# A change to a kernel

A Trainium2 kernel in raw Bass. Each change is traced through the code before it is run; then its result is given, and at the end why.

## The inputs

From the reference program:

~~~python
kernel_name = 'mk_conv_attn_hybrid_d4_conv_nhwc256_r2_5c16b1'
~~~

The reference program's inputs, by name, type and shape:

~~~text
x: float32 [1, 32, 32, 128]
L0_conv_qkv_w: float32 [384, 128]
L0_conv_qkv_b: float32 [384]
L0_conv_proj_w: float32 [128, 128]
L0_conv_proj_b: float32 [128]
L0_conv_rpb: float32 [8, 13, 13]
L1_conv_wq_proj: float32 [128, 128]
L1_conv_bq_proj: float32 [128]
L1_conv_wk_proj: float32 [128, 128]
L1_conv_bk_proj: float32 [128]
L1_conv_wv_proj: float32 [128, 128]
L1_conv_bv_proj: float32 [128]
L1_conv_wq_a: float32 [128, 128]
L1_conv_bq_a: float32 [128]
L1_conv_wk_a: float32 [128, 128]
L1_conv_bk_a: float32 [128]
L1_conv_wv_a: float32 [128, 128]
L1_conv_bv_a: float32 [128]
L1_conv_wo_a: float32 [128, 128]
L1_conv_bo_a: float32 [128]
L1_conv_conv_w: float32 [5, 5, 128, 128]
L1_conv_conv_b: float32 [128]
L1_conv_ln1_g: float32 [128]
L1_conv_ln1_b: float32 [128]
L1_conv_ln2_g: float32 [128]
L1_conv_ln2_b: float32 [128]
L2_attn_Wqkv: float32 [128, 384]
L2_attn_Wproj: float32 [128, 128]
L2_attn_bproj: float32 [128]
L2_ffn_Wr: float32 [128, 8]
L2_ffn_br: float32 [8]
L2_ffn_ln_g: float32 [8, 128]
L2_ffn_ln_b: float32 [8, 128]
L2_ffn_W1: float32 [8, 128, 512]
L2_ffn_b1: float32 [8, 512]
L2_ffn_W2: float32 [8, 512, 128]
L2_ffn_b2: float32 [8, 128]
L3_attn_W_q: float32 [128, 64]
L3_attn_W_k: float32 [128, 64]
L3_attn_W_v: float32 [128, 64]
L3_attn_W_o: float32 [64, 128]
L3_attn_b_o: float32 [128]
L3_ffn_gate_w: float32 [128, 8]
L3_ffn_gate_b: float32 [8]
L3_ffn_w1: float32 [8, 128, 512]
L3_ffn_b1: float32 [8, 512]
L3_ffn_w2: float32 [8, 512, 128]
L3_ffn_b2: float32 [8, 128]
~~~

## The kernel

This version passes the check below. Parts that the changes do not touch are left out, as marked.

~~~python
from contextlib import ExitStack
import concourse.bass as bass
from concourse import mybir
P = 128
IMG = 32
T = IMG * IMG // P
N = T * P
HALF = 512
F32 = mybir.dt.float32
F32R = mybir.dt.float32r
U32 = mybir.dt.uint32
U8 = mybir.dt.uint8
# ... lines 13 to 32 left out
U = 64
# ... lines 34 to 53 left out
ROWVEC = ["L0_conv_v_b", "L1_conv_bv_a", "L1_conv_bo_a", "L1_conv_ln1_g", "L1_conv_ln1_b", "L1_conv_ln2_g",
          "L1_conv_ln2_b", "L2_attn_bproj", "L3_attn_b_o"]
NROW = len(ROWVEC) * P + 2 * E
PASSES = ((0, 0), (0, 1), (1, 0))
NORMS = ["ln1", "ln2", "na", "nb", "nn", "nc", "nd"]
KINDS = {
    "turned_ps": [("x1t_ps", 2), ("n1t_ps", 2), ("gt_ps", 2), ("nb_tps", 2),
                  ("nn_tps", 2), ("nd_tps", 2)],
    "product_ps": [("l1_qp_ps", 2), ("l1_kp_ps", 2),
                   ("l1_vp_ps", 2), ("conv_ps", 2)],
    "values_ps": [("n0_v_ps", 2), ("l1_v_ps", 2)],
    "act_copied": [ ("l1_qp", 2),
# ... lines 66 to 72 stand in the diff
    "stack_ps": [("n0_st_ps", 16), ("n1_st_ps", 16)],
    "stack_parts": [("n0_x", 16), ("n1_x", 16)],
    "stack_rounded": [("n0_xh", 16), ("n1_xh", 16)],
    "stacked": [("n0_st", 16), ("n1_st", 16)],
# ... lines 77 to 98 left out
for _suffix in ("q_ps", "k_ps", "v_ps", "q", "k", "v"):
    KINDS["attention_" + _suffix] = [(f"{x}_{_suffix}", 2) for x in ("n2", "n3")]
# ... lines 101 to 110 left out
def build(nc, A, out):
    with ExitStack() as ctx:
# ... lines 113 to 118 left out
        def S(name):
            name = PLACE.get(name, (name, 0))[0]
            if name not in sems:
                sems[name] = ctx.enter_context(nc.semaphore(name))
            return sems[name]
        def at(name, k):
            return S(name), PLACE.get(name, (name, 0))[1] + k
        ps = ctx.enter_context(nc.psum_tensor("ps", [P, 8, HALF], F32))
# ... lines 127 to 140 left out
        rows = sb("rows", [P, NROW])
# ... lines 142 to 148 left out
        w3q = late[:, 4 * P:4 * P + 3 * U].rearrange("p (a u) -> p a u", a=3)
# ... lines 150 to 169 left out
        bK = tabs[:, 2 * N:3 * N].rearrange("p (t c) -> p t c", t=T)
# ... lines 171 to 173 left out
        xT = sb("xT", [P, N])
        nT = sb("nT", [P, N])
# ... lines 176 to 178 left out
        bT = sb("bT", [P, N])
# ... lines 180 to 183 left out
        aK = sb("aK", [P, T, P])
# ... lines 185 to 212 left out
        loc = sb("loc", [P, 2, T])
        sloc = sb("sloc", [T, 8])
        top8 = sb("top8", [T, 8])
        topi = sb("topi", [T, 8], U32)
# ... lines 217 to 224 left out
        before = sb("before", [P, T, E])
# ... lines 226 to 253 left out
        def row(name):
            k = ROWVEC.index(name) * P
            return rows[:, k:k + P]
# ... lines 257 to 259 left out
        def halves(t):
            return t[:, 0:HALF], t[:, HALF:N]
# ... lines 262 to 278 left out
        def _(sp):
            sp.dma_start(xT[:, :], A["xT"]).then_inc(S("x_in"), 16)
# ... lines 281 to 283 left out
            sp.dma_start(rows[:, :], A["rows"].partition_broadcast(P)).then_inc(S("row_in"), 16)
# ... lines 285 to 299 left out
            for i in range(2):
                sp.wait_ge(*at(f"y_ready_{i}", 1))
                sp.dma_start(out_v[:, 4 * i:4 * i + 4, :], aK[:, 4 * i:4 * i + 4, :]).then_inc(S("y_out"), 16)
            sp.wait_ge(*at("y_out", 2 * 16))
        @block.gpsimd
        def _(pool):
# ... lines 306 to 356 left out
            for layer, name in enumerate(("n0_q_b", "n1_q_b")):
                k = VEC[name][0]
                pool.tensor_scalar(qbias[:, layer, :], vcols[:, k:k + 4], HD8 ** -0.5, 0.0,
                                   ALU.mult, ALU.add).then_inc(S("q_bias"), 1)
# ... lines 361 to 380 left out
            def split_stacks(name):
                for t in range(T):
                    if t == 0:
                        pool.wait_ge(*at(f"{name}_st", 16))
                    if name == "n1" and t == T - 1:
# ... lines 386 to 388 left out
                    pool.tensor_tensor(qr[:, t % 2, :, :].rearrange("p (g a) n -> p g a n", a=2),
                                       qst[:, :, P * t:P * t + P].unsqueeze(2).broadcast_to([P, 4, 2, P]),
                                       mask2[:, :].unsqueeze(1).unsqueeze(3).broadcast_to([P, 4, 2, P]),
                                       ALU.mult).then_inc(S(f"{name}_qm"), 1)
                    pool.wait_ge(*at(f"{name}_qm", t + 1))
# ... lines 394 to 410 stand in the diff
                                       src[:, P * t:P * t + P].unsqueeze(1).broadcast_to([P, nh, P]),
                                       mask[:, :].unsqueeze(2).broadcast_to([P, nh, P]),
# ... lines 413 to 422 left out
            pool.memset(vaug1[:, :, U:U + 1], 1.0).then_inc(S("ones_cols"), 1)
# ... lines 424 to 427 left out
            for i in range(2):
                pool.tensor_tensor(kvpad[:, 2 + 16 * i:18 + 16 * i, 2:2 + IMG],
                                   halves(bT)[i].rearrange("p (r w) -> p r w", w=IMG),
                                   halves(cT)[i].rearrange("p (r w) -> p r w", w=IMG),
                                   ALU.add).then_inc(S("kvpad_ready"), 1)
            round_parts("n1")
# ... lines 434 to 454 stand in the diff
                    pool.wait_ge(*at("fw_in", 32))
                if e >= 2:
# ... lines 457 to 462 left out
            for e in range(E):
                dst = (bT, cT)[e % 2]
# ... lines 465 to 468 left out
                pool.tensor_scalar(dst[:, :], nT[:, :], col("L2_ffn_ln_g", e), col("L2_ffn_ln_b", e),
                                   ALU.mult, ALU.add).then_inc(S("m2_xe"), 1)
# ... lines 471 to 480 left out
            for t in range(0, T, 4):
                v = aK[:, t:t + 4, :]
                pool.wait_ge(*at("nc_norm", t + 4))
                link(pool.tensor_tensor(v, v, row("L3_attn_b_o").unsqueeze(1).broadcast_to([P, 4, P]), ALU.add))
                pool.tensor_tensor(v, v, bK[:, t:t + 4, :], ALU.add).then_inc(S("xb3_ready"), 1)
# ... lines 486 to 488 left out
            pool.tensor_tensor(xpart[:, 1, :, :], bK[:, :, :], xpart[:, 0, :, :].bitcast(F32), ALU.subtract).then_inc(S("x_low"), 1)
            pool.wait_ge(*at("m3_slot", 1))
            pool.tensor_tensor(slotd, ident[:, :].unsqueeze(1).broadcast_to([P, T, P]),
                               slot[:, :].unsqueeze(2).broadcast_to([P, T, P]), ALU.mult).then_inc(S("slot_diagonal"), 1)
            pool.wait_ge(*at("y_clean", 1))
            pool.tensor_tensor(aK[:, 0:4, :], aK[:, 0:4, :], cK[:, 0:4, :], ALU.add).then_inc(S("y_ready_0"), 1)
        @block.scalar
        def _(act):
# ... lines 497 to 504 left out
            def turned_half(dst, bank, ready, done, i, rows=P):
                act.wait_ge(*at(ready, i + 1))
                act.activation(halves(dst)[i][0:rows], ps[0:rows, bank + i, :], ACT.Copy).then_inc(S(done), 1)
# ... lines 508 to 519 left out
            def evac_pT(name, m, w):
# ... lines 521 to 523 left out
                act.activation(pT[:, m % 8, 0:w], ps[:, 4 + m % 2, 0:w], ACT.Copy).then_inc(S(f"{name}_pta"), 1)
            def o_copy(name, t, bank, rows=P):
                act.wait_ge(*at(f"{name}_ot", t + 1))
                act.activation(oT[0:rows, P * t:P * t + P], ps[0:rows, bank, 0:P], ACT.Copy).then_inc(S(f"{name}_oT"), 1)
            def output_steps(name, s):
                t, r = divmod(s - O_COPY, NH8)
                if r == 0 and 0 <= t < T:
                    act.wait_ge(*at(f"{name}_pv", 2 * t + 2))
                    act.activation(vsb[:, :, :], ps[:, 6 + t % 2, 0:2 * P].rearrange("p (a n) -> p a n", a=2),
                                   ACT.Copy).then_inc(S(f"{name}_vc"), 1)
# ... lines 534 to 537 left out
            act.activation(convw_high[:, :, :], convw[:, :, :], ACT.Copy).then_inc(S("conv_w_high"), 1)
# ... lines 539 to 554 left out
            act.activation(kv_high[:, :], kvpad.rearrange("p r w -> p (r w)"), ACT.Copy).then_inc(S("kv_high"), 1)
            def conv_out(i):
                act.wait_ge(*at("conv_ps", i + 1))
                act.activation(halves(eT)[i], ps[:, 3, :], ACT.Identity, bias=col("L1_conv_conv_b")).then_inc(S("gT_ready"), 1)
# ... lines 559 to 571 left out
                output_steps("n1", s - N1_V)
# ... lines 573 to 575 left out
            for s in range(T + 6):
# ... lines 577 to 585 left out
                if 0 <= t < T:
# ... lines 587 to 589 left out
                    act.activation(pT[:, t % 4, :], ps[:, 2 + t % 2, :], ACT.Copy).then_inc(S("n2_pta"), 1)
# ... lines 591 to 593 left out
            def expert_layer(pre, func):
                def x_high(e):
                    if e >= 2:
                        act.wait_ge(*at("m2_fc1", 8 * (e - 1)))
                    act.activation(xpart2[:, e % 2, 0, :], nT[:, :], ACT.Identity, bias=col("L2_ffn_ln_b", e),
# ... lines 599 to 603 left out
                for e in range(E):
# ... lines 605 to 613 left out
                    if e == 0:
                        for i in range(2):
                            act.wait_ge(*at(f"{pre}_cwt_ps", i + 1))
                            act.activation(cwT[:, HALF * i:HALF * i + HALF], ps[0:E, 4 + i, :],
                                           ACT.Copy).then_inc(S(f"{pre}_cwT"), 1)
            evac2(oT, (0, 1), "nb_tps", "nb_T")
            evac2(nT, (2, 3), "nn_tps", "m2_xT")
# ... lines 621 to 627 stand in the diff
                    if s >= 2:
                        act.wait_ge(*at("n3_pt", 2 * (s - 1)))
                    act.activation(pS[:, 2 * (s % 2):2 * (s % 2) + 2, :], ps[:, 2 * (s % 2):2 * (s % 2) + 2, :], ACT.Exp,
                                   bias=nmx[:, s, 0:1]).then_inc(S("n3_p"), 1)
                if s >= 3:
                    o_copy("n3", s - 3, 6 + (s - 3) % 2, U)
                t = s - 1
                if 0 <= t < T:
# ... lines 636 to 638 left out
                    act.activation(pT[:, 2 * (t % 2) + 1, :], ps[:, 5, :], ACT.Copy).then_inc(S("n3_pta"), 1)
            evac2(nT, (0, 1), "nd_tps", "nd_T")
            act.activation(xpart[:, 0, :, :], bK[:, :, :], ACT.Copy).then_inc(S("x_high"), 1)
            router_exp("m3")
            act.wait_ge(*at("m3_gathered", T))
            for c in (0, 2):
                w = min(HALF, SLOTS - HALF * c)
                act.activation(xg[:, HALF * c:HALF * c + w], ps[:, c, 0:w], ACT.Copy).then_inc(S("m3_xg_act"), 1)
                if c == 0:
                    act.wait_ge(*at("slotrow_ps", 1))
                    act.activation(slotrow[:, :].rearrange("p (a n) -> p a n", a=2), ps[:, 6:8, :],
                                   ACT.Copy).then_inc(S("slotrow"), 1)
            def turned_high(g):
                act.wait_ge(*at("m3_turned_ps", g + 1))
                k0, k1 = TURNS[g]
                act.activation(ypart[:, 0, k0:k1, :], ps[:, 1 + g % 2, 0:P * (k1 - k0)].rearrange("p (k c) -> p k c", c=P),
                               ACT.Copy).then_inc(S("m3_high"), 1)
# ... lines 656 to 667 left out
            for i in range(2):
                act.wait_ge(*at("m3_combined", 15 + 5 * i))
                act.activation(halves(cT)[i], ps[:, 3 + i, :], ACT.Copy).then_inc(S("m3_outT"), 1)
        @block.tensor
        def _(pe):
            def mm(dst, lhsT, rhs, start=True, stop=True):
                return pe.matmul(dst, lhsT, rhs, start=start, stop=stop, skip_group_check=True)
            def turn4(bank, srcs, cols=P, rows=P):
                for j, src in enumerate(srcs):
                    ins = pe.transpose(ps[0:rows, bank, cols * j:cols * j + cols], src, ident[0:cols, 0:cols])
                return ins
            def product(ready, banks, w, src, rows=P):
                for i in range(2):
                    mm(ps[0:rows, banks[i], :], w, halves(src)[i]).then_inc(S(ready), 1)
            def values(ready, banks, src, w, n):
                for t in range(T):
                    ins = mm(ps[:, banks[t // 4], n * (t % 4):n * (t % 4) + n], src[:, P * t:P * t + P], w)
                    if t % 4 == 3:
                        ins.then_inc(S(ready), 1)
            def tokens_to_channels(ready, banks, src, norm):
                for i in range(2):
                    pe.wait_ge(*at(norm, 4 * i + 4))
                    turn4(banks[i], [src[:, 4 * i + j, :] for j in range(4)]).then_inc(S(ready), 1)
            def bias_columns(part):
# ... lines 692 to 696 left out
                for jj in range(16):
                    for r in range(ROWS):
                        ins = mm(ps[32 * r:32 * r + 32, 4 + jj // 4, 128 * (jj % 4):128 * (jj % 4) + NH8 * LR],
                                 shift[:, 16 * part + jj, :], rpbT[:, :, 3 - r:3 - r + LR])
                ins.then_inc(S("bias_ps"), 1)
            def group_average(i, bank):
# ... lines 703 to 705 left out
                mm(ps[:, bank, 0:2], gavg[:, :], ge[:, :]).then_inc(S("gn_avg"), 1)
# ... lines 707 to 709 left out
            pe.wait_ge(*at("g0_norm", 2))
            pe.wait_ge(*at("gn_read", 1))
            def stack_products(name, k_src, k_w, q_src, q_w):
# ... lines 713 to 718 stand in the diff
                        ins = mm(ps[32 * q:32 * q + 32, u % 4, :], w[:, 32 * g:32 * g + 32], halves(src)[i])
                    ins.then_inc(S(f"{name}_st_ps"), 1)
            stack_products("n0", nT, w0[:, 1, :], nT, w0[:, 0, :])
            bias_columns(1)
            pe.wait_ge(*at("n0_x", 16))
            values("n0_v_ps", (0, 1), nT, w0[:, 2, :], P)
# ... lines 725 to 728 left out
            def attention(name, scores, banks, s_free, t_lag, v_lag, srcs, values_of, every, project):
                for s in range(HEADS + v_lag + 17):
# ... lines 731 to 744 left out
                    if s < HEADS:
                        t, h = divmod(s, NH8)
                        if h == 0:
                            pe.wait_ge(*at(f"{name}_qm", t + 1))
                            if name == "n1":
# ... lines 750 to 753 left out
                        if name == "n1":
                            for i in range(2):
                                if 0 <= s - CONV_START[i] < 25:
                                    conv_tap(i, s - CONV_START[i])
                                if s == CONV_TURN[i]:
                                    pe.wait_ge(*at("gT_ready", i + 1))
                                    turn4(3, [halves(eT)[i][:, P * j:P * j + P] for j in range(4)]).then_inc(S("gt_ps"), 1)
# ... lines 761 to 766 stand in the diff
                    m = s - v_lag
                    if 0 <= m < HEADS and m % 4 == 3:
                        t, h = divmod(m - 3, NH8)
                        for i in range(4):
# ... lines 771 to 776 stand in the diff
                        for j, v in enumerate(vs):
                            for i in range(4):
                                k = (HD8 + 1) * (h + i)
                                ins = mm(ps[32 * i:32 * i + 32, 6 + t % 2, P * (h // 4):P * (h // 4) + P], v[:, k:k + 32],
                                         pT[:, (m - 3 + i) % 8, P * j:P * j + P], start=j == 0, stop=j == len(vs) - 1)
                        ins.then_inc(S(f"{name}_pv"), 1)
            def n0_scores(t, h, bank):
                return mm(bank[:, 0:P * (n0_hi(t) - n0_lo(t))], qr[:, t % 2, h, :], kr[:, h // 2, P * n0_lo(t):P * n0_hi(t)])
            attention("n0", n0_scores, N0_S, "n0_sr", N0_T, N0_V,
                      lambda m: [arena_s(m // NH8)[:, m % NH8, P * j:P * j + P] for j in range(n0_w(m) // P)],
                      lambda t: [vaug[:, k, :] for k in range(n0_lo(t), n0_hi(t))], N0_ACT,
                      lambda t, bank: mm(bank, w0[:, 3, :], oT[:, P * t:P * t + P]))
# ... lines 789 to 791 left out
            product("l1_qp_ps", (0, 1), w1[:, 0, :], nT)
            pe.wait_ge(*at("gn_read", 2))
            product("l1_kp_ps", (2, 3), w1[:, 1, :], nT)
            product("l1_vp_ps", (4, 5), w1[:, 2, :], nT)
# ... lines 796 to 811 stand in the diff
            def conv_tap(i, k):
                if k == 0 and i:
                    pe.wait_ge(*at("g_tok", 1))
                dy, dx = divmod(k, 5)
                for j, (a, b) in enumerate(PASSES):
                    ins = mm(ps[:, 3, :], convw_parts[a][:, k, :], kv_parts[b][:, 16 * i + dy:16 * i + dy + 16, dx:dx + IMG],
# ... lines 818 to 825 stand in the diff
                      lambda m: [pS8[:, m % 8, P * j:P * j + P] for j in range(KV)], lambda t: [vfil[:, t % 2, j, :] for j in range(KV)], N1_ACT,
                      lambda t, bank: mm(bank, oT[:, P * t:P * t + P], w1[:, 6, :]))
            def projections(name, norm, wq, wk, wv, rows):
                for i in range(2):
                    pe.wait_ge(*at(f"{norm}_norm", 4 * i + 4))
# ... lines 831 to 838 stand in the diff
            pe.wait_ge(*at("g_tok", 2))
            pe.wait_ge(*at("n1_add", T))
            pe.wait_ge(*at("late_in", 16))
            projections("n2", "na", w2a[:, 0:P], w2a[:, P:2 * P], w2a[:, 2 * P:3 * P], P)
# ... lines 843 to 845 left out
            for s in range(T + 6):
                if s < T:
# ... lines 848 to 850 left out
                    for h in range(NH4):
                        mm(ps[:, s % 2, P * h:P * h + P], qm[:, s % 2, h, :],
                           bT[:, P * s:P * s + P]).then_inc(S("n2_s"), 1)
# ... lines 854 to 860 left out
                if 0 <= t < T:
# ... lines 862 to 864 left out
                    turn4(2 + t % 2, [pS[:, t % 4, P * h:P * h + P] for h in range(NH4)]).then_inc(S("n2_pt"), 1)
# ... lines 866 to 874 left out
                if 0 <= t < T:
# ... lines 876 to 878 left out
                    mm(ps[:, 7, 0:P], oT[:, P * t:P * t + P], w2p[:, :]).then_inc(S("n2_proj"), 1)
# ... lines 880 to 886 left out
            def experts(pre, x_ready, w_ready):
# ... lines 888 to 910 left out
                for e in range(E):
                    x_ready(e)
                    w_ready(e, 0)
                    for c in range(2 * FC):
# ... lines 915 to 919 left out
                        for k, (a, b) in enumerate(PASSES):
                            ins = mm(ps[:, c % 4, :], wpart2[:, e % 2, a, P * (c // 2):P * (c // 2) + P],
                                     halves(xpart2[:, e % 2, b, :])[c % 2], start=k == 0, stop=k == 2)
# ... lines 923 to 932 left out
            tokens_to_channels("nb_tps", (0, 1), bK, "nb_norm")
# ... lines 934 to 940 left out
                for name in ("m2_x_high", "m2_x_low", "m2_w_high", "m2_w_low"):
                    pe.wait_ge(*at(name, e + 1))
# ... lines 943 to 949 stand in the diff
            for s in range(T + 4):
                if s < T:
                    if s >= 2:
                        pe.wait_ge(*at("n3_p", s - 1))
                    for i in range(2):
                        ins = mm(ps[:, 2 * (s % 2) + i, :], aT[0:U, P * s:P * s + P], bT[0:U, HALF * i:HALF * i + HALF])
                    ins.then_inc(S("n3_s"), 1)
                t = s - 2
                if 0 <= t < T:
# ... lines 959 to 962 left out
                    for k in range(T):
                        ins = mm(ps[:, 6 + t % 2, 0:U + 1], pT[:, 2 * (t % 2) + k // 4, P * (k % 4):P * (k % 4) + P],
# ... lines 965 to 967 left out
                if 0 <= t < T:
                    pe.wait_ge(*at("n3_o", t + 1))
                    pe.transpose(ps[0:U, 6 + t % 2, 0:P], oK[:, t % 2, 0:U], ident[:, :]).then_inc(S("n3_ot"), 1)
                t = s - 1
                if 0 <= t < T:
                    pe.wait_ge(*at("n3_p", t + 1))
                    for i in range(2):
                        if t >= 1:
                            pe.wait_ge(*at("n3_pta" if i else "n3_ptd", t))
                        turn4(4 + i, [pS[:, 2 * (t % 2) + i, P * j:P * j + P] for j in range(4)]).then_inc(S("n3_pt"), 1)
                t = s - 3
                if 0 <= t < T:
                    pe.wait_ge(*at("n3_oT", t + 1))
                    mm(ps[:, 6 + t % 2, 0:P], oT[0:U, P * t:P * t + P], w3o[:, :]).then_inc(S("n3_proj"), 1)
# ... lines 982 to 986 left out
            mm(ps[:, 3, E:T * E], ones[:, :], before[:, 0:T - 1, :], start=False).then_inc(S("m3_pos"), 1)
# ... lines 988 to 1009 left out
            def m3_turn(g):
# ... lines 1011 to 1014 left out
                turn4(1 + g % 2, [yT[:, P * k:P * k + P] for k in range(k0, k1)]).then_inc(S("m3_turned_ps"), 1)
            def m3_out_turn(i):
                pe.wait_ge(*at("m3_outT", i + 1))
                turn4(5 + i, [halves(cT)[i][:, P * j:P * j + P] for j in range(4)]).then_inc(S("m3_out_ps"), 1)
# ... lines 1019 to 1060 left out
        def _(dve):
            link = Chain(dve, S("dve_chain"))
            def group_norm(i, bank, norm):
# ... lines 1064 to 1068 left out
                dve.scalar_tensor_tensor(ge[:, 1:2], mv[:, 0, 0, 0:1], mv[:, 0, 0, 0:1], mv[:, 0, 0, 1:2],
                                         ALU.mult, ALU.add).then_inc(S("gn_stats"), 1)
# ... lines 1071 to 1074 left out
                dve.tensor_scalar(gv[:, :], gv[:, :], -1.0, 1e-5, ALU.mult, ALU.add).then_inc(S("g_var"), 1)
# ... lines 1076 to 1081 left out
            def mean_of(name, t):
# ... lines 1083 to 1085 left out
                if t % 4 == 3:
                    dve.wait_ge(*at(f"{name}_norm_mv", t + 1))
                    dve.tensor_scalar(ve[:, k, t - 3:t + 1], mv[:, k, t - 3:t + 1, 1], 1e-5, None,
                                      ALU.add).then_inc(S(f"{name}_var"), 1)
# ... lines 1090 to 1106 left out
            def bias_tables(part):
# ... lines 1108 to 1110 left out
                for k, (tab, l0, l1) in enumerate(((tab_i, 0, LR), (tab_t, ROWS, LR), (tab_b, 0, 8))):
                    for h in range(0, NH8, 4):
                        ins = dve.tensor_tensor(
                            tab[:, h:h + 4, :, 16 * part:16 * part + 16], x[:, h:h + 4, l0:l1, :],
# ... lines 1115 to 1122 stand in the diff
                    dve.scalar_tensor_tensor(dst[:, g, HALF * i:HALF * i + HALF], pT[:, 4 + v % 4, :],
                                             neglo[:, 1 - v % 2:2 - v % 2], pT[:, v % 4, :],
                                             ALU.mult, ALU.add).then_inc(S(f"{name}_st"), 1)
# ... lines 1126 to 1128 left out
            def evac_values(ready, done, banks, dst, bias=None, halves_of=(0, 1)):
                for i in halves_of:
                    dve.wait_ge(*at(ready, i + 1))
                    d = dst(i)
                    w = d.shape[1] * d.shape[2] * d.shape[3]
                    src = ps[:, banks[i], 0:w].rearrange("p (t h d) -> p t h d", t=4, h=d.shape[2])
                    if bias is None:
                        ins = dve.tensor_copy(d, src)
                    else:
                        ins = dve.tensor_tensor(d, src, bias.rearrange("p (h d) -> p h d", d=HD8).unsqueeze(1)
                                                .broadcast_to(list(d.shape)), ALU.add)
                    ins.then_inc(S(done), 1)
            dve.wait_ge(*at("row_in", 16))
            def vaug_heads(i):
# ... lines 1143 to 1146 left out
            evac_values("n0_v_ps", "n0_v", (0, 1), vaug_heads, row("L0_conv_v_b"))
# ... lines 1148 to 1162 left out
            for s in range(HEADS + N0_V + 17):
                t, r = divmod(s - N0_V - O_ADD, NH8)
                if r == 0 and 0 <= t < T:
                    dve.wait_ge(*at("n0_proj", t + 1))
                    v = xT[:, P * t:P * t + P]
                    dve.scalar_tensor_tensor(v, ps[:, 6 + t % 2, 0:P], col("L0_conv_proj_b"), v,
                                             ALU.add, ALU.add).then_inc(S("n0_add"), 1)
# ... lines 1170 to 1173 left out
                if s < HEADS:
# ... lines 1175 to 1182 left out
                    dve.tensor_tensor_reduce(arena_s(t)[:, h, 0:w], ps[:, s % 4, 0:w],
                                             tab[:, h, :, :].rearrange("p l j -> p (l j)"), 1.0, -FMAX,
                                             ALU.add, ALU.max, mx[:, t % 2, h:h + 1]).then_inc(S("n0_sr"), 1)
# ... lines 1186 to 1193 left out
            for i in range(2):
                dve.wait_ge(*at("l1_kp_ps", i + 1))
                dve.tensor_scalar(halves(bT)[i], ps[:, 2 + i, :], col("L1_conv_bk_proj"), None, ALU.add).then_inc(S("l1_kp"), 1)
            dve.wait_ge(*at("l1_qp", 2))
            dve.wait_ge(*at("l1_kp", 2))
            for i, src in enumerate((aT, bT)):
                dve.tensor_reduce(loc[:, i, :], src[:, :].rearrange("p (t n) -> p t n", t=T), AX.X,
                                  ALU.add).then_inc(S("loc_sum"), 1)
# ... lines 1202 to 1220 stand in the diff
                r = dve.value_load(topi[t:t + 1, j:j + 1], min_val=0, max_val=T - 1)
                dve.tensor_copy(kfil[:, t % 2, :, P * j:P * j + P],
                                kst[:, :, bass.ds(r * P, P)]).then_inc(S("k_gathered"), 1)
            def gain_tile(name, src, gain, t):
                dve.wait_ge(*at(f"{name}_norm_mv", t + 1))
                dve.scalar_tensor_tensor(src[:, t, :], src[:, t, :], mv[:, NORMS.index(name) % 3, t, 0:1], row(gain),
                                         ALU.subtract, ALU.mult).then_inc(S(f"{name}_norm_gain"), 1)
            def add_tile(name, src, plus, t):
                dve.wait_ge(*at(f"{name}_root", t // 4 + 1))
                dve.wait_ge(*at(f"{name}_norm_gain", t + 1))
                dve.scalar_tensor_tensor(plus[:, t, :], src[:, t, :], rstd[:, NORMS.index(name) % 3, t:t + 1], plus[:, t, :],
                                         ALU.mult, ALU.add).then_inc(S(f"{name}_norm"), 1)
            def early_norms(s):
                def tile(first):
                    return s - first if first <= s < first + 4 else None
                if (t := tile(48)) is not None:
                    gain_tile("ln1", bK, "L1_conv_ln1_g", t)
                if (t := tile(50)) is not None:
                    dve.wait_ge(*at("g_tok", 1))
                    add_tile("ln1", bK, cK, t)
                if (t := tile(51)) is not None:
                    dve.wait_ge(*at("ln1_norm", t + 1))
                    stats_of("ln2", cK, t)
                if (t := tile(52)) is not None:
                    mean_of("ln2", t)
                if (t := tile(53)) is not None:
                    gain_tile("ln2", cK, "L1_conv_ln2_g", t)
                if (t := tile(57)) is not None:
                    add_tile("ln2", cK, aK, t)
                if (t := tile(58)) is not None:
                    dve.wait_ge(*at("ln2_norm", t + 1))
                    stats_of("na", aK, t)
                if (t := tile(59)) is not None:
# ... lines 1254 to 1261 stand in the diff
                    gather_keys(t, r)
                t, r = divmod(s - N1_V - O_ADD, NH8)
                if r == 0 and 0 <= t < T:
                    dve.wait_ge(*at("n1_proj", t + 1))
                    dve.tensor_tensor(bK[:, t, :], ps[:, 6 + t % 2, 0:P], bK[:, t, :], ALU.add).then_inc(S("n1_add"), 1)
                if r == 1 and 0 <= t < T:
                    dve.wait_ge(*at("n1_add", t + 1))
                    stats_of("ln1", bK, t)
                if r == 2 and 0 <= t < T:
                    mean_of("ln1", t)
                if s in CONV_ADD:
                    residual("gt_ps", "g_tok", (3, 3), cK, "L1_conv_ln1_b", (CONV_ADD.index(s),))
                t, r = divmod(s - N1_V - O_NORM, NH8)
                if r == 0 and 0 <= t < T:
                    dve.wait_ge(*at("n1_vt", t + 1))
                    normalise("n1", t, 6 + t % 2, NH8, HD8, 32)
                if s < HEADS:
                    dve.wait_ge(*at("n1_s", s + 1))
                    dve.tensor_reduce(nmx[:, s // NH8, s % NH8:s % NH8 + 1], ps[:, s % N1_S, :], AX.X, ALU.max,
                                      negate=True).then_inc(S("n1_nmx"), 1)
                m = s - N1_T
# ... lines 1283 to 1288 stand in the diff
                dve.tensor_scalar(halves(aT)[i], ps[:, 2 + i, :], HD4 ** -0.5, None, ALU.mult).then_inc(S("n2_q"), 1)
            def n2_values(i):
                evac_values("n2_v_ps", "n2_v", (6, 7), lambda i: vaug4[:, 4 * i:4 * i + 4, :, 0:HD4], halves_of=(i,))
            for t in range(4, T):
                gain_tile("ln1", bK, "L1_conv_ln1_g", t)
            dve.wait_ge(*at("g_tok", 2))
            for t in range(4, T):
                add_tile("ln1", bK, cK, t)
# ... lines 1297 to 1300 left out
            for t in range(4, T):
                add_tile("ln2", cK, aK, t)
            half_stats("na", aK, 1, "ln2")
            dve.wait_ge(*at("ones_cols", 3))
            n2_values(0)
# ... lines 1306 to 1312 stand in the diff
                    if s >= 4:
                        dve.wait_ge(*at("n2_pt", s - 3))
                    v = pS[:, s % 4, :].rearrange("p (h k) -> p h k", h=NH4)
                    dve.tensor_tensor(v, ps[:, s % 2, :].rearrange("p (h k) -> p h k", h=NH4),
                                      band[:, :].unsqueeze(1).broadcast_to([P, NH4, P]), ALU.add).then_inc(S("n2_sr"), 1)
# ... lines 1318 to 1320 left out
                if 0 <= t < T:
                    dve.wait_ge(*at("n2_add", t + 1))
                    stats_of("nb", aK, t)
                t = s - 3
                if 0 <= t < T:
                    dve.wait_ge(*at("n2_pv", t + 1))
                    normalise("n2", t, 4 + t % 2, NH4, HD4)
# ... lines 1328 to 1333 stand in the diff
                    mean_of("nb", t)
            dve.wait_ge(*at("n2_add", T))
            def over_experts(v):
                return v.unsqueeze(2).broadcast_to([P, T, E])
            def router_logits(pre, k, bank):
                dve.wait_ge(*at(f"{pre}_lg_ps", 2))
                link(dve.tensor_tensor(lg[:, :, :], ps[:, bank, 0:T * E].rearrange("p (t e) -> p t e", e=E),
                                       rrow[:, k, :].unsqueeze(1).broadcast_to([P, T, E]), ALU.add))
# ... lines 1342 to 1344 left out
            tril = tril8[:, :, :].unsqueeze(1).broadcast_to([P, T, E, E])
            def rank_experts():
                li = lg[:, :, :].unsqueeze(3).broadcast_to([P, T, E, E])
                lj = lg[:, :, :].unsqueeze(2).broadcast_to([P, T, E, E])
# ... lines 1349 to 1351 left out
                link(dve.tensor_tensor(cmp_, cmp_, cm2, ALU.add))
                link(dve.tensor_reduce(rank[:, :, :], cmp_, AX.X, ALU.add))
            def x_low(e):
# ... lines 1355 to 1358 left out
                dve.tensor_tensor(xpart2[:, e % 2, 1, :], (bT, cT)[e % 2][:, :], xpart2[:, e % 2, 0, :].bitcast(F32),
# ... lines 1360 to 1364 left out
            def accumulate(pre, acc):
                for e in range(E):
# ... lines 1367 to 1369 left out
                    for t in range(T):
# ... lines 1371 to 1374 left out
                        dve.scalar_tensor_tensor(acc[:, t, :], ps[:, 4 + 2 * (e % 2) + t // 4, P * (t % 4):P * (t % 4) + P],
                                                 cw[:, t, e:e + 1], acc[:, t, :],
                                                 ALU.mult, ALU.add).then_inc(S(f"{pre}_acc"), 1)
# ... lines 1378 to 1399 left out
            for i in range(2):
                dve.wait_ge(*at("m2_b2_ps", i + 1))
                v = aK[:, 4 * i:4 * i + 4, :]
                dve.tensor_tensor(v, ps[:, 6 + i, :].rearrange("p (t c) -> p t c", t=4), v, ALU.add).then_inc(S("m2_b2"), 1)
# ... lines 1404 to 1408 left out
            for i in range(2):
                dve.wait_ge(*at("n3_q_ps", i + 1))
# ... lines 1411 to 1414 left out
            for s in range(T + 4):
# ... lines 1416 to 1434 left out
                if 0 <= t < T:
                    dve.wait_ge(*at("n3_proj", t + 1))
                    dve.tensor_tensor(aK[:, t, :], ps[:, 6 + t % 2, 0:P], aK[:, t, :], ALU.add).then_inc(S("n3_add"), 1)
# ... lines 1438 to 1453 left out
            dve.tensor_tensor(before[:, 4:T, :], before2[:, 4:T, :], before2[:, 0:4, :], ALU.add).then_inc(S("m3_before"), 1)
# ... lines 1455 to 1467 left out
            dve.tensor_scalar(slot[:, :], slot[:, :], -1.0, None, ALU.add).then_inc(S("m3_slot"), 1)
# ... lines 1469 to 1488 left out
            for e in range(E):
# ... lines 1490 to 1493 left out
                dve.tensor_scalar(yT[:, CAP * e:CAP * e + CAP], ps[:, 0 if e % 2 else 7, 0:CAP], col("L3_ffn_b2", e), 0.5,
                                  ALU.add, ALU.mult).then_inc(S("m3_y"), 1)
# ... lines 1496 to 1511 left out
            for i in range(2):
# ... lines 1513 to 1520 left out
                if i == 1:
                    dve.wait_ge(*at("y_clean", 2))
                    dve.tensor_tensor(r, r, y, ALU.add).then_inc(S("y_ready_1"), 1)
# ... lines 1524 to 1564 left out
~~~

## The check

Each version is built for the chip and then run in the instruction-level simulator with its race detector on. The run must end, and the outputs must be finite and agree with the reference within bounds. A version can fail by a data race, a semaphore race, a deadlock, NaN or inf, wrong values, a read of memory that it has not written, or a refusal by the build. The simulator fills memory that was never written with NaN and refuses most reads of bytes that still belong to an earlier tile. The race detector takes semaphore waits and drains, with what follows from them, as order. Queue order serves between TensorE's matmuls and transposes, except in the row-tile case below; on another engine it does not order a compute instruction's write after an earlier compute instruction's read, whatever the distance. It also counts as data races, when nothing orders them, two engines on one PSUM bank and 32-partition quadrant, reads included; two matmuls from different row tiles of one tiling mode into one bank and quadrant; and two Pool instructions in which different Q7 cores both read or both write the same 16 partitions, the cores being counted from each operand's start partition. A wait on an engine's compute instruction covers its earlier compute instructions. Most reads of SBUF or PSUM bytes last written under another tensor's name are refused, padding included.

## Change 1, to the kernel above

~~~diff
--- before.py
+++ after.py
@@ -66,7 +66,7 @@
                    ("l1_vp", 2), ("gT_ready", 2),
                    ("nb_T", 2), ("m2_xT", 2), ("nd_T", 2)],
     "dve_made": [("n0_v", 2), ("l1_kp", 2), ("loc_sum", 2), ("loc_ready", 1),
-                 ("l1_v", 2), ("topi_ready", 1), ("x1_tok", 2), ("n1_tok", 2), ("g_tok", 2)],
+                 ("topi_ready", 1), ("l1_v", 2), ("x1_tok", 2), ("n1_tok", 2), ("g_tok", 2)],
     "normalised": [("g0_norm", 2), ("g1_norm", 2)],
     "pool_made": [("kvpad_zero", 1), ("kvpad_ready", 2), ("xb2_ready", 2),
                   ("xb3_ready", 2)],
@@ -394,17 +394,26 @@
                     if name == "n1":
                         if t >= 2:
                             pool.wait_ge(*at("n1_pv", 2 * (t - 1)))
+                        if t == 0:
+                            pool.wait_ge(*at("topi_ready", 1))
+                            pool.wait_ge(*at("l1_v", 2))
                         for j in range(KV):
                             r = pool.value_load(topi[t:t + 1, j:j + 1], min_val=0, max_val=T - 1)
                             pool.tensor_tensor(vfil[:, t % 2, j:j + 1, :], vaug[:, bass.ds(r, 1), :],
                                                ones[:, 0:1].unsqueeze(2).broadcast_to([P, 1, VW]),
                                                ALU.mult).then_inc(S("v_gathered"), 1)
                             pool.wait_ge(*at("v_gathered", KV * t + j + 1))
+            def add_bias(i):
+                v = aK[:, 4 * i:4 * i + 4, :]
+                pool.wait_ge(*at("na_norm", 4 * i + 4))
+                pool.tensor_tensor(v, v, row("L2_attn_bproj").unsqueeze(1).broadcast_to([P, 4, P]),
+                                   ALU.add).then_inc(S("xb2_ready"), 1)
             def split_heads(name, src, mask, nh, scores, tiles=T):
                 for t in range(tiles):
-                    if t == 0:
-                        for i in (0, 1):
-                            pool.wait_ge(*at(f"{name}_q", i + 1))
+                    if t == 2:
+                        add_bias(1)
+                    if t % 4 == 0:
+                        pool.wait_ge(*at(f"{name}_q", t // 4 + 1))
                     if t >= 2:
                         pool.wait_ge(*at(scores, nh * (t - 1)))
                     pool.tensor_tensor(qm[:, t % 2, 0:nh, :],
@@ -434,21 +443,15 @@
             pool.wait_ge(*at("kv_high", 1))
             pool.tensor_tensor(kv_low, kvpad.rearrange("p r w -> p (r w)"), kv_high[:, :].bitcast(F32),
                                ALU.subtract).then_inc(S("kv_low"), 1)
-            pool.wait_ge(*at("topi_ready", 1))
-            pool.wait_ge(*at("l1_v", 2))
             split_stacks("n1")
             token_root("ln2", 0)
             pool.wait_ge(*at("k_gathered", KV * T))
             pool.memset(vaug4[:, :, :, HD4:HD4 + 1], 1.0).then_inc(S("ones_cols"), 1)
             pool.wait_ge(*at("ones_cols", 3))
             token_root("na", 0)
+            add_bias(0)
             for name in ("ln1", "ln2", "na"):
                 token_root(name, 1)
-            for t in range(0, T, 4):
-                v = aK[:, t:t + 4, :]
-                pool.wait_ge(*at("na_norm", t + 4))
-                pool.tensor_tensor(v, v, row("L2_attn_bproj").unsqueeze(1).broadcast_to([P, 4, P]),
-                                   ALU.add).then_inc(S("xb2_ready"), 1)
             split_heads("n2", aT, mask4, NH4, "n2_s")
             def w_high(e):
                 if e == 0:
@@ -621,7 +624,8 @@
             expert_layer("m2", ACT.Gelu)
             for i in range(2):
                 turned_half(nT, 0, "nc_tps", "nc_T", i)
-                turned_half(bT, 4, "n3_k_ps", "n3_k", i, U)
+                act.wait_ge(*at("n3_q_ps", i + 1))
+                act.activation(halves(bT)[i][0:U], ps[U:2 * U, 2 + i, :], ACT.Copy).then_inc(S("n3_k"), 1)
             for s in range(T + 3):
                 if s < T:
                     act.wait_ge(*at("n3_nmx", s + 1))
@@ -713,6 +717,9 @@
                 for u in range(16):
                     w, src = (q_w, q_src) if u % 2 else (k_w, k_src)
                     g, i = divmod(u // 2, 2)
+                    if name == "n1" and u == 10:
+                        pe.wait_ge(*at("loc_ready", 1))
+                        mm(ps[0:T, 6, 0:T], loc[:, 0, :], loc[:, 1, :]).then_inc(S("sloc_ps"), 1)
                     if u >= 4:
                         pe.wait_ge(*at(f"{name}_x", u - 3))
                     for q in range(4):
@@ -761,6 +768,8 @@
                     m = s - t_lag
                     if 0 <= m < HEADS:
                         pe.wait_ge(*at(f"{name}_p", m + 1))
+                        if name == "n1" and m == 0:
+                            pe.wait_ge(*at("x1_tok", 2))
                         if m >= 2:
                             copied(pe, name, m - 2, every)
                         turn4(4 + m % 2, srcs(m)).then_inc(S(f"{name}_pt"), 1)
@@ -771,6 +780,8 @@
                             copied(pe, name, m - 3 + i, every)
                         if h == 0 and t >= 2:
                             pe.wait_ge(*at(f"{name}_add", t - 1))
+                        if h == 0 and name == "n1" and t == 0:
+                            pe.wait_ge(*at("n1_tok", 2))
                         if h == 0 and name == "n1":
                             pe.wait_ge(*at("v_gathered", KV * (t + 1)))
                         vs = values_of(t)
@@ -796,16 +807,15 @@
             pe.wait_ge(*at("l1_qp", 2))
             pe.wait_ge(*at("l1_kp", 2))
             stack_products("n1", bT, w1[:, 4, :], aT, w1[:, 3, :])
-            pe.wait_ge(*at("loc_ready", 1))
             pe.wait_ge(*at("l1_vp", 2))
-            mm(ps[0:T, 6, 0:T], loc[:, 0, :], loc[:, 1, :]).then_inc(S("sloc_ps"), 1)
             pe.wait_ge(*at("n1_x", 16))
             values("l1_v_ps", (0, 1), cT, w1[:, 5, :], P)
+            for i in range(2):
+                turn4(4 + i, [halves(xT)[i][:, P * j:P * j + P] for j in range(4)]).then_inc(S("x1t_ps"), 1)
+            pe.wait_ge(*at("topi_ready", 1))
+            for i in range(2):
+                turn4(6 + i, [halves(nT)[i][:, P * j:P * j + P] for j in range(4)]).then_inc(S("n1t_ps"), 1)
             pe.wait_ge(*at("l1_v", 2))
-            for i in range(2):
-                turn4(i, [halves(xT)[i][:, P * j:P * j + P] for j in range(4)]).then_inc(S("x1t_ps"), 1)
-            for i in range(2):
-                turn4(2 + i, [halves(nT)[i][:, P * j:P * j + P] for j in range(4)]).then_inc(S("n1t_ps"), 1)
             for name in ("conv_w_high", "conv_w_low", "kv_high", "kv_low"):
                 pe.wait_ge(*at(name, 1))
             pe.wait_ge(*at("topi_ready", 1))
@@ -818,8 +828,6 @@
                              start=k == 0 and j == 0, stop=k == 24 and j == 2)
                 if k == 24:
                     ins.then_inc(S("conv_ps"), 1)
-            pe.wait_ge(*at("x1_tok", 2))
-            pe.wait_ge(*at("n1_tok", 2))
             def n1_scores(t, h, bank):
                 return mm(bank, qr[:, t % 2, h, :], kfil[:, t % 2, h // 2, :])
             attention("n1", n1_scores, N1_S, "n1_p", N1_T, N1_V,
@@ -831,8 +839,11 @@
                     turn4(i, [bK[:, 4 * i + j, :] for j in range(4)]).then_inc(S(f"{norm}_tps"), 1)
                     pe.wait_ge(*at(f"{norm}_T", i + 1))
                     x = halves(nT)[i]
-                    mm(ps[0:rows, 2 + i, :], wq, x).then_inc(S(f"{name}_q_ps"), 1)
-                    mm(ps[0:rows, 4 + i, :], wk, x).then_inc(S(f"{name}_k_ps"), 1)
+                    if wk is None:
+                        mm(ps[:, 2 + i, :], wq, x).then_inc(S(f"{name}_q_ps"), 1)
+                    else:
+                        mm(ps[:, 2 + i, :], wq, x).then_inc(S(f"{name}_q_ps"), 1)
+                        mm(ps[:, 4 + i, :], wk, x).then_inc(S(f"{name}_k_ps"), 1)
                     for j in range(4):
                         ins = mm(ps[:, 6 + i, rows * j:rows * j + rows], x[:, P * j:P * j + P], wv)
                     ins.then_inc(S(f"{name}_v_ps"), 1)
@@ -943,7 +954,7 @@
             experts("m2", m2_parts, m2_w)
             pe.wait_ge(*at("w3_in", 16))
             pe.wait_ge(*at("m2_acc", T * E))
-            projections("n3", "nc", w3q[:, 0, :], w3q[:, 1, :], w3q[:, 2, :], U)
+            projections("n3", "nc", w3q[:, 0:2, :].rearrange("p a u -> p (a u)"), None, w3q[:, 2, :], U)
             pe.wait_ge(*at("n3_q", 2))
             pe.wait_ge(*at("n3_k", 2))
             pe.wait_ge(*at("n3_v", 2))
@@ -1115,8 +1126,16 @@
                             rmask[:, k, l0:l1].unsqueeze(1).unsqueeze(3).broadcast_to([P, 4, l1 - l0, 16]), ALU.add)
                     ins.then_inc(S("tab_ready"), 1)
             bias_tables(0)
+            def pick_regions():
+                dve.wait_ge(*at("sloc_ps", 1))
+                link(dve.tensor_copy(sloc[:, :], ps[0:T, 6, 0:T]))
+                link(dve.max(top8[:, :], sloc[:, :]))
+                dve.max_index(topi[:, :], top8[:, :], sloc[:, :]).then_inc(S("topi_ready"), 1)
+                dve.wait_ge(*at("topi_ready", 1))
             def stack_lows(name):
                 for v in range(16):
+                    if name == "n1" and v == 12:
+                        pick_regions()
                     g, i = divmod(v // 2, 2)
                     dst = qst if v % 2 else kr if name == "n0" else kst
                     dve.wait_ge(*at(f"{name}_xh", v + 1))
@@ -1202,19 +1221,11 @@
             dve.wait_ge(*at("loc_sum", 2))
             dve.tensor_scalar(loc[:, :, :], loc[:, :, :], 1.0 / P, None, ALU.mult).then_inc(S("loc_ready"), 1)
             stack_lows("n1")
-            evac_values("l1_v_ps", "l1_v", (0, 1), vaug_heads, row("L1_conv_bv_a"))
-            dve.wait_ge(*at("sloc_ps", 1))
-            link(dve.tensor_copy(sloc[:, :], ps[0:T, 6, 0:T]))
-            link(dve.max(top8[:, :], sloc[:, :]))
-            dve.max_index(topi[:, :], top8[:, :], sloc[:, :]).then_inc(S("topi_ready"), 1)
-            dve.wait_ge(*at("topi_ready", 1))
             def residual(ready, done, banks, dst, bias, halves_of=(0, 1)):
                 for i in halves_of:
                     dve.wait_ge(*at(ready, i + 1))
                     dve.tensor_tensor(dst[:, 4 * i:4 * i + 4, :], ps[:, banks[i], :].rearrange("p (t c) -> p t c", t=4),
                                       row(bias).unsqueeze(1).broadcast_to([P, 4, P]), ALU.add).then_inc(S(done), 1)
-            residual("x1t_ps", "x1_tok", (0, 1), aK, "L1_conv_ln2_b")
-            residual("n1t_ps", "n1_tok", (2, 3), bK, "L1_conv_bo_a")
             def gather_keys(t, j):
                 if t >= 2:
                     dve.wait_ge(*at("n1_s", NH8 * (t - 1)))
@@ -1254,8 +1265,10 @@
                     mean_of("na", t)
                 if (t := tile(64)) is not None:
                     normalise_tile("na", aK, bK, t)
+            dve.wait_ge(*at("n1_st", 16))
             for j in range(KV):
                 gather_keys(0, j)
+            evac_values("l1_v_ps", "l1_v", (0, 1), vaug_heads, row("L1_conv_bv_a"))
             for s in range(HEADS + N1_V + 17):
                 t, r = divmod(s + NH8 - 2, NH8)
                 if r < KV and 0 < t < T:
@@ -1283,6 +1296,10 @@
                 if 0 <= m < HEADS and not by_act(m, N1_ACT):
                     evac_pT("n1", m, HALF)
                 early_norms(s)
+                if s in (1, 2):
+                    residual("x1t_ps", "x1_tok", (4, 5), aK, "L1_conv_ln2_b", (s - 1,))
+                if s in (3, 4):
+                    residual("n1t_ps", "n1_tok", (6, 7), bK, "L1_conv_bo_a", (s - 3,))
             dve.wait_ge(*at("n1_add", T))
             def n2_queries(i):
                 dve.wait_ge(*at("n2_q_ps", i + 1))
@@ -1306,7 +1323,6 @@
             normalise_half("na", aK, bK, 1)
             n2_queries(1)
             n2_values(1)
-            dve.wait_ge(*at("xb2_ready", 2))
             for s in range(T + 7):
                 if s < T:
                     dve.wait_ge(*at("n2_s", NH4 * (s + 1)))
@@ -1328,6 +1344,7 @@
                 t = s - 5
                 if 0 <= t < T:
                     dve.wait_ge(*at("n2_proj", t + 1))
+                    dve.wait_ge(*at("xb2_ready", t // 4 + 1))
                     dve.tensor_tensor(aK[:, t, :], ps[:, 7, 0:P], aK[:, t, :], ALU.add).then_inc(S("n2_add"), 1)
                 t = s - 6
                 if 0 <= t < T:
~~~

### Trace

**Step 1, hunks in order.**
- KINDS `dve_made`: `topi_ready` moves before `l1_v` (offsets 7 and 8).
- Pool `split_stacks`: the waits on `topi_ready` and `l1_v` move inside t==0, after the qr write.
- Pool: `add_bias(i)` is new, on `aK` and `xb2_ready`; `split_heads` waits for `n2_q` by halves.
- Pool: the old waits and the old bias loop go; `add_bias(0)` follows `token_root("na", 0)`.
- ACT: n3 keys come from `ps[U:2 * U, 2 + i, :]`, gated by `n3_q_ps`.
- PE: the sloc matmul moves to u==10 (bank 6).
- PE: `x1_tok` and `n1_tok` waits move into attention; x1t moves to banks 4,5 and n1t to 6,7.
- PE: `projections` gains a joint q/k matmul.
- DVE: `pick_regions` at v==12; `gather_keys(0, j)` before `l1_v`; residuals at s=1..4; `xb2_ready` waited per tile.

**Step 2, shared counter `dve_made`.** Do DVE's increments still follow the list? n0_v reaches 2, l1_kp 4, loc_sum 6, loc_ready 7. `pick_regions` runs in `stack_lows("n1")` and gives 8. `evac_values("l1_v_ps", ...)` gives 10. Residuals at s=1,2 give 12, at s=3,4 give 14. `g_tok` follows at `CONV_ADD`, which needs 25 conv taps first. The order matches the list, so the moved KINDS entry is needed and correct. Pool order for `pool_made` is also kept: kvpad, then `add_bias(0)`, `add_bias(1)`, then xb3. `turned_ps` remains x1t, n1t, gt.

**Step 3, the sloc loop.** Can PE and DVE block each other? PE at u=10 has passed `n1_x` 6 (from u=9) and waits `loc_ready`, which DVE raises before `stack_lows("n1")`. DVE at v=12 has finished v=0..11, needing `n1_xh` up to 12. PE supplies u=10,11 after the sloc matmul without needing any lows past v=11: u=11 waits `n1_x` 8. DVE then waits `sloc_ps`, already issued. There is no cycle on the printed lines. Whether `sloc_ps` shares a counter is left out.

Bank 6: stack products use `u % 4`, so 0..3, and l1_vp uses 4,5. The former bank-6 readers end with DVE's `n0_add`, which precedes `loc_ready` on DVE; that wait covers them.

**Step 4, topi and gather.** `pick_regions` links copy and max, then waits `topi_ready` itself, so `value_load` later reads a finished `topi`. The gather reads one region's columns, picked by `topi`, in all four groups of `kst`; `dve.wait_ge(*at("n1_st", 16))` orders it after the last low. `gather_keys(0, j)` has no t>=2 wait. Pool's `value_load` of topi follows its own `topi_ready` wait, and the read of `vaug` follows `l1_v` 2. The qr write at t=0 precedes those waits; could PE's n0 reads of qr still run? Pool waits `n1_st` 16, behind DVE's `n0_sr` consumption of every n0 score, so those matmuls are complete.

**Step 5, PSUM banks of x1t and n1t.** Banks 4,5 last held l1_vp, read by ACT; `pe.wait_ge(*at("l1_vp", 2))` stands before. Bank 6 holds sloc, read by DVE; PE waits `topi_ready` first, and that increment comes after the copy. Bank 7 last served n0 projection, covered by `loc_ready`. Afterwards, attention writes 4 + m%2 only after `x1_tok` 2 at m==0, and 6 + t%2 only after `n1_tok` 2 at m=3 (t=0, h=0). Bank 7 waits by the same count. Banks 0,1 for scores wait `l1_v` 2; banks 2,3 have only stack contents, released by `n1_x` 16. Every removed wait has its bank covered.

**Step 6, does the moved residual deadlock?** PE at s = N1_T waits `x1_tok` 2 before the first n1_pt. DVE gives the second at the end of s=2, after `n1_s` 3. In that iteration DVE may run `evac_pT` for m = 2 - N1_T. If N1_T were 2 and m=0 were DVE's, DVE would wait for a transpose that PE withholds. With N1_T of 3 or more, m is negative at s=2 and PE has issued three scores. N1_T's value is on a left-out line, so the printed text does not show the failure. For `n1_tok`, PE blocks at s = N1_V+3, with score 4 issued and transposes ahead of it in program order; DVE needs just s=4, so that closes when N1_V is at least the transpose lag.

**Step 7, `aK` and `bK` values.** First `bK` use after n1t is `n1_add`, behind `n1_proj`; PE's projection follows the pv that waited `n1_tok`. `aK` is first used in `add_tile("ln2", ...)` at s=57. `bK` lies in `tabs`, last read by n0's scores on DVE long before. The reads see written, ordered data.

**Step 8, the bias add.** `add_bias(0)` waits `na_norm` 4. DVE produces it at s=64..67 from na's first root, which Pool emitted immediately before; the roots of halves 1 come later and are not needed for it. `add_bias(1)` waits `na_norm` 8, after all roots, and DVE no longer waits for `xb2_ready` ahead of its n2 loop. Pool t=0,1 reads `aT` columns 0..255, half 0, under `n2_q` 1; t=4 waits 2. DVE adds into `aK[:, t]` after `xb2_ready` t//4+1. The half-1 statistics on DVE read only tiles 4..7, before `na_norm` 8. Does removing the blanket wait expose other Pool work? The first `n2_s` depends on `n2_qm`, hence on Pool's earlier roots, so that order survives.

**Step 9, n3 projection.** `w3q[:, 0:2, :]` is 128 contiguous columns of `late`, so M=128: q lands in partitions 0-63, k in 64-127. ACT reads from partition 64 and writes `bT` at 0; both start on a quadrant, 64 wide. DVE's query read (slice left out) wants partitions 0-63 of the same bank. The Trainium skill's PSUM page says different quadrants of one bank may be accessed together, so the two readers are clear of each other. Scores overwrite banks 2,3 only after `n3_q`, `n3_k` and `n3_v` 2. `n3_k_ps` is last in its counter, and its printed waiter is replaced. `m2_acc` still precedes the projection into all four quadrants.

**Step 10, weighing.** No printed line yields a fault. The riskiest new access is PE's reuse of bank 6, from sloc to n1t to pv; the `topi_ready` and `n1_tok` waits close it. The remaining doubt is a deadlock from the left-out N1_T, followed by hidden counter placement of `sloc_ps`. The forecast is that the version should pass.

Verdict before the run: it passes the check (chance of passing: 82 in 100).

### Result

The version passed the check.

## Why change 1 passed

A near version deadlocked:

~~~text
DeadlockException: Deadlock detected!
simulate(): machine quiescent with 32 timeline(s) still parked — deadlock:
  core 0 I-1364: parked on SemWait { wait: SyncWait { sync_type: semaphore, id: 164, ant_name: Some("row_maxima"), wait_mode: sem_ge_imm, wait_value: Some(9), wait_reg: None }, receive_overhead_ns: 8 }
  core 0 I-3158: parked on SemWait { wait: SyncWait { sync_type: semaphore, id: 138, ant_name: Some("dve_made"), wait_mode: sem_ge_imm, wait_value: Some(10), wait_reg: None }, receive_overhead_ns: 29 }
[cut]
~~~

From that version to this one:

~~~diff
--- before.py
+++ after.py
@@ -67,5 +67,5 @@
                    ("nb_T", 2), ("m2_xT", 2), ("nd_T", 2)],
     "dve_made": [("n0_v", 2), ("l1_kp", 2), ("loc_sum", 2), ("loc_ready", 1),
-                 ("l1_v", 2), ("topi_ready", 1), ("x1_tok", 2), ("n1_tok", 2), ("g_tok", 2)],
+                 ("topi_ready", 1), ("l1_v", 2), ("x1_tok", 2), ("n1_tok", 2), ("g_tok", 2)],
     "normalised": [("g0_norm", 2), ("g1_norm", 2)],
     "pool_made": [("kvpad_zero", 1), ("kvpad_ready", 2), ("xb2_ready", 2),
~~~

The easiest place to break was the shared `dve_made` counter. `at` adds each name's `PLACE` offset (lines left out; the near run fits list order), so the KINDS order must match the order in which DVE increments. DVE now runs `pick_regions` at v == 12 of `stack_lows("n1")`, before `evac_values("l1_v_ps", ...)`. With `("topi_ready", 1), ("l1_v", 2)` the counts are `n0_v` 2, `l1_kp` 4, `loc_sum` 6, `loc_ready` 7, `topi_ready` 8, `l1_v` 10. `dve.wait_ge(*at("topi_ready", 1))` therefore asks for 8, which the preceding `max_index` has just supplied.

The near version kept `("l1_v", 2), ("topi_ready", 1)`. The same wait then asks for 9 + 1 = 10 while the counter stands at 8, and the two missing `l1_v` increments come later on the same DVE queue. DVE parks behind itself. The message shows this value: `dve_made`, `wait_value: Some(10)`. I-3158 may be that DVE wait or PE's `pe.wait_ge(*at("topi_ready", 1))` after `n1_x` 16, which asks for the same value; the message names no engine. Pool's wait for the same value comes after `at(f"{name}_st", 16)`, which DVE at v == 12 has not supplied. The `row_maxima` wait is likely a consequence.

The rule, from the code and confirmed by the message, is that names sharing one counter must be incremented in listed order.

On a chip. No chip run of this version is shown, and a pass in the simulator leaves that open.

The trace in hindsight. Step 2 decided it: it recounted `dve_made` through 7, 8, 10, 12 and 14 and called the moved KINDS entry "needed and correct", which is exactly the one edit separating the near deadlock from this pass. Step 6 rested on the left-out value of N1_T and step 3 on the left-out place of `sloc_ps`; the clean run settles that neither deadlocks here. Step 9 left the DVE query slice open, and the pass settles it for the simulator only.

To carry over. When an increment moves past another on a counter shared through an offset table, recount the table against the engine's new issue order, including waits the engine places on its own increment.
